# A change to a kernel

A Trainium2 kernel in raw Bass. Each change is traced through the code before it is run; then its result is given, and at the end why.

## The inputs

The reference program's inputs, by name, type and shape:

~~~text
x: float32 [1250, 512]
src: int32 [20000]
dst: int32 [20000]
edge_attr_8: float32 [20000, 8]
edge_type_2: int32 [20000]
edge_weight: float32 [20000]
L0_gnn_weight: float32 [512, 512]
L0_gnn_bias: float32 [512]
L1_gnn_basis1: float32 [30, 512, 512]
L1_gnn_att1: float32 [2, 30]
L1_gnn_gate_w1: float32 [2, 512, 1]
L1_gnn_root1: float32 [512, 512]
L1_gnn_bias1: float32 [512]
L1_gnn_basis2: float32 [30, 512, 512]
L1_gnn_att2: float32 [2, 30]
L1_gnn_gate_w2: float32 [2, 512, 1]
L1_gnn_root2: float32 [512, 512]
L1_gnn_bias2: float32 [512]
L2_gnn_W: float32 [512, 512]
L2_gnn_b: float32 [512]
L3_gnn_Wq: float32 [512, 512]
L3_gnn_bq: float32 [512]
L3_gnn_Wk: float32 [512, 512]
L3_gnn_bk: float32 [512]
L3_gnn_Wv: float32 [512, 512]
L3_gnn_bv: float32 [512]
L3_gnn_Wo: float32 [512, 512]
L3_gnn_bo: float32 [512]
~~~

## The kernel

This version passes the check below. Parts that the changes do not touch are left out, as marked.

~~~python
from contextlib import ExitStack
import concourse.bass as bass
from concourse import mybir
F32 = mybir.dt.float32
F16 = mybir.dt.float16
BF16 = mybir.dt.bfloat16
I32 = mybir.dt.int32
ALU = mybir.AluOpType
ACT = mybir.ActivationFunctionType
AX = mybir.AxisListType
P = 128
NODES = 1250
NT = -(-NODES // P)
NN = NT * P
# ... lines 15 to 18 left out
CH = EDGES // EC
HALF = CH // 2
HEADS = 8
DK = D // HEADS
# ... lines 23 to 32 left out
FIXED = 4
MORE = 2
BIG = 1e30
QUADS = 2
RB = 256
NRB = NN // RB
STEPS = QUADS * NRB * NT
# ... lines 40 to 43 left out
BC = 8
# ... lines 45 to 55 left out
def gnn_resnorm(nc, a, out):
    ctx = ExitStack()
    with ctx:
        def sb(name, shape, dt):
            return ctx.enter_context(nc.sbuf_tensor(name, shape, dt))
        def sem(name):
            return ctx.enter_context(nc.semaphore(name))
        def dram(name, shape, dt):
            return nc.dram_tensor(name, shape, dt, kind="Internal").ap()
        bias_d = dram("bias_d", (DUMP + GC * P, HEADS), F32)
# ... lines 66 to 69 left out
        max_d = dram("max_d", (QUADS, NT * 4, P), F16)
# ... lines 71 to 86 left out
        qkb = sb("qkb", [DK, 2, HEADS], F32)
        w_b = W[:, :, :, :].rearrange("p a b c -> p (a b c)")
        r1 = R1[:, :]
        r1f = R1[:, :].bitcast(F32)
        r2 = R2[:, :]
        r3 = R3[:, :]
        CT = R1[:, :].rearrange("p (r k n) -> p r k n", r=2, k=NT)
        A16 = r2.bitcast(F16).rearrange("p (q k n) -> p q k n", q=2, k=NT)
# ... lines 95 to 111 left out
        key = r3[:, NT * D + 2 * NN:NT * D + 2 * NN + CH]
        o = 0
        def tmp(n):
# ... lines 115 to 117 left out
            return r1f[:, o - n:o]
# ... lines 119 to 149 left out
        SUPS = r1f[:, NT * NN - NT * D:NT * NN].bitcast(F16).rearrange("p (q k f) -> p q k f", q=2, k=NT)
        wst_first = r1f[:, NT * NN // 2 - 4 * D:NT * NN // 2].bitcast(F16).rearrange(
# ... lines 152 to 155 left out
        eq = r2[:, o:o + CH * CW // 2].bitcast(F16).rearrange("p (c w) -> p c w", c=CH)
        o += CH * CW // 2
        valA = r2[:, o:o + CH * MA // 2].bitcast(F16).rearrange("p (c m) -> p c m", m=MA)
        o += CH * MA // 2
        brow = r2[:, o:o + 2 * D].rearrange("p (a n) -> p a n", a=2)
# ... lines 161 to 169 left out
        BASIS_FIRST = [four(r2, NT * NN - (4 - n) * 4 * D) for n in range(4)]
        BASIS_1 = [four(w_b, 0), four(w_b, 4 * D), four(r3, NT * D), four(r3, NT * D + 4 * D)]
        BASIS_2 = [four(r2, 8 * D), four(r2, 12 * D)]
        wst_1 = staged(w_b, 8 * D)
        wst_2 = staged(r2, 16 * D)
# ... lines 175 to 178 left out
        def whole(at):
            return r2[:, at:at + FT * D].rearrange("p (f n) -> p f n", f=FT)
# ... lines 181 to 183 left out
        HT = r2[:, o:o + D]
        o += D
        bhl = r2[:, o:o + BC * HEADS].bitcast(F16).rearrange("p (c m) -> p c m", c=BC)
        o += BC * HEADS
        bramp = r2[:, o:o + GC * EC // 2].bitcast(F16)
        BM = r2[:, 0:GC * BC * EC // 2].bitcast(F16).rearrange("p (c e) -> p c e", c=BC)
        BMW = r2[:, GC * BC * EC // 2:GC * BC * EC].bitcast(F16).rearrange("p (c e) -> p c e", c=BC)
        BK = r2[:, FT * D:FT * D + 2 * BC * EC].rearrange("p (s n) -> p s n", s=2)
        o = FT * D
        def tmp2(n):
# ... lines 194 to 196 left out
            return r2[:, o - n:o]
# ... lines 198 to 204 left out
        o = 2 * HEADS * NN // 2 + NN // 2 + RB
        def kept(n):
# ... lines 207 to 209 left out
            return r2[:, o - n:o]
        attr = kept(CH * HEADS).rearrange("p (c h) -> p c h", h=HEADS)
        idx = kept(CH).bitcast(I32)
        bkey = kept(CH)
        bmax = kept(HEADS)
        bmax1 = kept(1)
        diag8 = kept(HEADS)
        first = kept(BC)
# ... lines 218 to 229 left out
        def halves(region, slot, n):
            return region[0:n, slot * HEADS * NN // 2:(slot + 1) * HEADS * NN // 2].bitcast(F16).rearrange(
                "p (h n) -> p h n", h=HEADS)
        QHH = halves(r2, 0, P)
        QL = halves(r2, 1, DK + 1)
        KHD = halves(r2, 1, P)[DK:P]
        KHL = halves(r3, 0, P)
        KH = halves(r3, 1, DK + 1)
        half = NT * NN // 2
        VA = r1f[:, 0:NT * D].rearrange("p (k h e) -> p k h e", k=NT, h=HEADS)
        o1 = NT * D
        mx = r1f[:, o1:o1 + NT * HEADS].rearrange("p (q k h) -> p q k h", q=QUADS, k=NT)
        mxk = r1f[:, o1 + 80:o1 + 160].rearrange("p (q m) -> p q m", q=QUADS)
        mxT = r1f[:, o1 + 160:o1 + 160 + P].bitcast(F16).rearrange("p (q n) -> p q n", q=QUADS)
        o1 += 160 + P
        mvs = r1f[:, o1:o1 + 2 * NT].rearrange("p (k u) -> p k u", u=2)
        rstds = r1f[:, o1 + 2 * NT:o1 + 3 * NT]
        o1 += 3 * NT
        rden = r1f[:, o1:o1 + QUADS * RB].rearrange("p (q r) -> p q r", q=QUADS)
        assert o1 + QUADS * RB <= half
        nmask = r1f[:, half:2 * half].bitcast(BF16).rearrange("p (i n) -> p i n", i=NT)
        o2 = HEADS * NN
        junk = r2[:, o2:o2 + NN // 2].bitcast(F16)
        negative = r2[0:DK, o2 + NN // 2 + P:o2 + NN // 2 + P + DK // 2].bitcast(F16)
# ... lines 254 to 260 stand in the diff
        PS = ctx.enter_context(nc.psum_tensor("PS", [P, 8, 512], F32))
        def mm_out(b, n, m=P):
            return PS[0:m, b, 0:n]
        edges_in = sem("edges_in")
        brow_zero = sem("brow_zero")
        const = sem("const")
        vs = sem("vs")
        ext_t = sem("ext_t")
        tab_out = sem("tab_out")
        tab_in = sem("tab_in")
        ready = sem("ready")
        b16_made = sem("b16_made")
        zero_made = sem("zero_made")
        zero_out = sem("zero_out")
        own_made = sem("own_made")
        hot_made = sem("hot_made")
        more_made = sem("more_made")
        more_used = sem("more_used")
# ... lines 279 to 354 left out
        qkl_made = sem("qkl_made")
        qk_copied = sem("qk_copied")
        k_copied = sem("k_copied")
        v_done = sem("v_done")
        v_made = sem("v_made")
        mt_done = sem("mt_done")
        nmask_made = sem("nmask_made")
        s_done = sem("s_done")
        s_used = sem("s_used")
        mxk_made = sem("mxk_made")
        mxt_done = sem("mxt_done")
        mx_made = sem("mx_made")
        mx_out = [sem(f"mx_out{q}") for q in range(QUADS)]
        mrow_in = [sem(f"mrow_in{q}") for q in range(QUADS)]
        kone_made = sem("kone_made")
        wo_in = sem("wo_in")
        bias_rd = [sem(f"bias_rd{i}") for i in range(NB)]
        st_done = sem("st_done")
# ... lines 373 to 378 stand in the diff
        y_made = sem("y_made")
        p_done = sem("p_done")
        r_made = sem("r_made")
        stats_made = sem("stats_made")
        std4_made = sem("std4_made")
        out_sem = sem("out_sem")
        block = ctx.enter_context(nc.Block())
        def within(v, least, most):
            return nc.s_assert_within(v, least, most,
                                      skip_runtime_bounds_check_because="made on the chip from chunk numbers")
        def tile_ranges(eng, t4):
            ap = tab[:, bass.ds(t4 * 4, 4)]
            _, vals = nc.values_load_multi_w_load_instructions(ap, engines=(eng.engine,), min_val=0,
                                                                max_val=2 ** 31 - 1)
            ranges = []
            for p in vals:
                first = within((p >> 8) & 255, 0, CH - FIXED - 1)
                end = within(first + (p & 255) + FIXED, FIXED + 1, CH)
                ranges.append((first, end, eng.snap(p >> 16)))
# ... lines 398 to 415 left out
                return [("v", FT + t // 3, t % 3)]
            return []
        def finished(o_, t):
            return [(kind, g) for kind, g, n in portions(o_, t) if n == 2]
        def lessened(o_, t):
            return [6 * (o_ + 1) + n for n, at in enumerate((4, 7, 9, 12, 15, 17)) if at == t and o_ < FT - 1]
        turns = [("q", g) for g in range(6)] + [("v", 0)]
        turns += [w for o_ in range(FT) for t in range(2 * NT) for w in finished(o_, t)] + [("m", 1)]
        turn_bank = [6, 7, 4, 5] + [6 + s % 2 for s in range(4, len(turns))]
        def BANK_OF(kind, g):
            return turn_bank[turns.index((kind, g))]
        def TURNED(i):
            return PS[:, 2 * (i % 2):2 * (i % 2) + 2, :].rearrange("p a b -> p (a b)").bitcast(F16)
        def mixes_of(i):
            return range(min(M0 + 3 * i, MIXES), min(M0 + 3 * i + 3, MIXES))
        def MIXED(m):
            return 2 if m % 2 == 0 else 5 if m < M0 else 0 if m < MIXES else 1
        def bias_at(n):
# ... lines 434 to 439 stand in the diff
        def _(sp):
            sp.dma_start(dcm_i[0:HALF, :, :], a["dst_c"].rearrange("(g c) e -> c g e", g=2)).then_inc(ends_in, 16)
            sp.dma_start(src_i, a["src_t"]).then_inc(edges_in, 16)
            sp.dma_start(dst_i, a["dst_t"]).then_inc(edges_in, 16)
            sp.dma_start(typ_i, a["type_t"]).then_inc(edges_in, 16)
            sp.dma_start(wgt, a["weight_t"]).then_inc(edges_in, 16)
            for i in range(2):
                sp.dma_start(gw[:, i, :, :], a[f"gate_w{i + 1}_t"].rearrange("p (t r) -> p t r", r=RELS)).then_inc(
                    small_in, 16)
            sp.dma_start(qkb[:, 0, :], a["bq_t"]).then_inc(small_in, 16)
            sp.dma_start(qkb[:, 1, :], a["bk_t"]).then_inc(small_in, 16)
            sp.wait_ge(brow_zero, 1)
            for n, name in enumerate(BIASES):
                sp.dma_start(brow[32 * (n % 4):32 * (n % 4) + 2, n // 4, :],
                             a[name].rearrange("(u n) -> u n", u=1).broadcast_to([2, D])).then_inc(small_in, 16)
            def load_basis(m):
                layer, s = divmod(m, MIXES)
                landed = basis2_in[m % 2] if layer else basis_in[m % 4]
# ... lines 458 to 555 left out
            def load_bias(t):
                rb, j = divmod(t, NT)
                n = HEADS * width(rb)
                sp.dma_start(BR[t % NB][:, 0:n], bias_d[0:DUMP, :].rearrange("(c r) h -> c (r h)", r=NN)[
                    j * P:(j + 1) * P, 2 * rb * BW:2 * rb * BW + n]).then_inc(bias_rd[t % NB], 16)
# ... lines 561 to 570 left out
            sp.wait_ge(s_used, NT * HEADS)
            load_bias(2)
            for t in range(NB, NRB * NT):
                sp.wait_ge(p_made, max(n + 1 for n in range(STEPS) if ORDER[n][0] == t - NB))
# ... lines 575 to 581 left out
        def _(pool):
# ... lines 583 to 622 left out
                pool.wait_ge(o_done, 4 + k)
                for n in range(ZE + ZB + 2 * k, ZE + ZB + 2 * k + 2):
                    zeros(n)
            pool.wait_ge(o_done, NT)
            pool.wait_ge(w_in[0], 16 * 4)
            for n in range(ZE + ZB + 8, ZF):
                zeros(n)
            pool.iota(bramp, [[-1, GC * EC]], base=GC * EC, channel_multiplier=0,
                      allow_small_or_imprecise_dtypes=True).then_inc(bramp_made, 1)
            pool.wait_ge(zero_out, 16 * ZF)
            for b in range(BATCHES):
                if b == BATCHES - 1:
                    pool.wait_ge(loops_out, NT)
                    pool.memset(KH[DK:DK + 1, :, :], MSCALE).then_inc(kone_made, 1)
                pool.wait_ge(bsl_made, b + 1)
                for c in range(b * BC, (b + 1) * BC):
                    if c and c % GC == 0:
                        pool.wait_ge(scattered, 16 * c)
# ... lines 641 to 646 stand in the diff
        def _(dve):
            V = nc.vector
            chain = [0]
            def step(ins):
                chain[0] += 1
                ins.then_inc(vs, 1)
                dve.wait_ge(vs, chain[0])
            dve.sem_inc(more_made, CH)
            dve.wait_ge(const, CONST)
            V.tensor_scalar(minus16, ident16[:, :], -1.0, None, ALU.mult).then_inc(minus_made, 1)
            V.memset(fix16[:, 0:96], 0.0)
            V.tensor_tensor(fix16[:, 96:128], ident16[:, 64:96], ident16[:, 96:128], ALU.subtract).then_inc(fix_made, 1)
            step(V.tensor_scalar(jpi[:, 1:2], jpi[:, 0:1], FT - 1, None, ALU.bitwise_and))
            step(V.tensor_copy(jp[:, 0:1], jpi[:, 1:2]))
            V.tensor_scalar(jmask, iota16[:, 0:FT], jp[:, 0:1], None, ALU.is_equal).then_inc(jmask_made, 1)
            V.memset(PS[:, 2, :], 0.0)
            V.memset(PS[:, 5, :], 0.0).then_inc(ps_zero, 1)
            dve.wait_ge(ends_in, 16)
# ... lines 665 to 672 left out
            step(V.tensor_scalar(bound[0:TT, 1:2], pidx[0:TT, :], float(CW), float(CW - 1), ALU.mult, ALU.add))
            step(V.tensor_scalar(ramp[0:TT, :], iota16[0:TT, 0:CH], -1.0, float(CH), ALU.mult, ALU.add))
# ... lines 675 to 681 left out
            step(V.tensor_scalar(lohi[0:TT, 0:1], lohi[0:TT, 0:1], -1.0, float(CH), ALU.mult, ALU.add))
            step(V.tensor_scalar(lohi[0:TT, 0:1], lohi[0:TT, 0:1], float(CH - FIXED - 1), None, ALU.min))
            step(V.tensor_scalar(ramp[0:TT, :], iota16[0:TT, 0:CH], 1.0, None, ALU.add))
            step(V.tensor_tensor(val[0:TT, :], cond[0:TT, :], ramp[0:TT, :], ALU.mult))
            step(V.tensor_reduce(lohi[0:TT, 1:2], val[0:TT, :], AX.X, ALU.max))
            step(V.scalar_tensor_tensor(lohi[0:TT, 1:2], lohi[0:TT, 0:1], float(FIXED + 1), lohi[0:TT, 1:2], ALU.add, ALU.max))
            V.scalar_tensor_tensor(visits[0:TT, :], lohi[0:TT, 1:2], -float(FIXED), lohi[0:TT, 0:1], ALU.add,
# ... lines 689 to 694 left out
            step(V.scalar_tensor_tensor(part_col[0:EC, :], parts[0:EC, :], -float(CW), part_col[0:EC, :], ALU.mult,
                                        ALU.add))
            for test, by in ((ALU.is_lt, -1.0), (ALU.is_ge, 1.0)):
                edge = 0.0 if by < 0 else float(CW)
                step(V.tensor_scalar(over[0:EC, :], part_col[0:EC, :], edge, by, test, ALU.mult))
                step(V.tensor_tensor(parts[0:EC, :], parts[0:EC, :], over[0:EC, :], ALU.add))
                step(V.scalar_tensor_tensor(part_col[0:EC, :], over[0:EC, :], -float(CW), part_col[0:EC, :], ALU.mult,
                                            ALU.add))
            step(V.scalar_tensor_tensor(key[0:EC, :], parts[0:EC, :], float(NN), rowf[0:EC, :], ALU.mult, ALU.add))
# ... lines 704 to 708 left out
            step(V.tensor_tensor(bound[0:TT, 0:1], PS[0:TT, 3, 0:1], lohi[0:TT, 1:2], ALU.subtract))
            step(V.tensor_scalar(bound[0:TT, 0:1], bound[0:TT, 0:1], float(CH), None, ALU.add))
# ... lines 711 to 730 left out
            V.memset(PS[:, 2, NODES - 2 * D:NN - 2 * D], 0.0)
            V.memset(PS[:, 5, NODES - 2 * D:NN - 2 * D], 0.0).then_inc(pad_zero, 1)
            dve.wait_ge(tab_in, 16)
            def make(rng, t4, j):
                lo, hi, off = rng
                def fixed(m):
                    V.tensor_scalar(hot[0:EC, FIXED * (j % 2) + m, 0:NODES], iota16[0:EC, 0:NODES], base[0:EC, bass.ds(t4, 1), j],
                                    key[0:EC, bass.ds(lo + m, 1)], ALU.add, ALU.is_equal).then_inc(hot_made, 1)
                dve.wait_ge(built, t4 * 4 + (j + 1))
                fixed(0)
                with dve.Fori(lo + FIXED, hi) as c:
                    v = c + off
                    dve.wait_ge(more_used, v + 1)
                    V.tensor_scalar(flat(more[0:EC, bass.ds(v & (MORE - 1), 1), 0:NODES]), iota16[0:EC, 0:NODES],
                                    base[0:EC, bass.ds(t4, 1), j], key[0:EC, bass.ds(c, 1)], ALU.add,
# ... lines 746 to 757 left out
            step(V.tensor_reduce(lowrow, ident[:, :].rearrange("p (g u) -> p g u", u=32)[:, :, 1], AX.X, ALU.add))
            step(V.tensor_scalar(lowrow, lowrow, -1.0, None, ALU.mult))
            step(V.tensor_copy(b16[:, :, :], brow))
            V.scalar_tensor_tensor(b16[:, :, :], b16[:, :, :], lowrow, brow, ALU.mult, ALU.add).then_inc(b16_made, 1)
            with dve.Fori(1, NT) as t4:
                windows(t4)
            def turned_low(n, i):
                dve.wait_ge(xth_made, (n - 1) * NT + i + 1)
                V.tensor_tensor(XT16[:, 1, :, i * P:(i + 1) * P],
                                PS[:, 6 + i % 2, :].rearrange("p (a b) -> p a b", a=FT),
# ... lines 768 to 777 left out
            def norm(s, i):
# ... lines 779 to 781 left out
                if s == 3:
                    V.scalar_tensor_tensor(x, z, dis[:, i:i + 1], x, ALU.mult, ALU.add).then_inc(o_used, 1)
                else:
                    V.tensor_tensor(x, z, x, ALU.add).then_inc(o_used, 1)
# ... lines 786 to 810 left out
            for k in range(1, NT):
                z_low(1, k)
                if k == 2:
# ... lines 814 to 816 left out
                    V.scalar_tensor_tensor(bdf[0:HALF, :, :], bdf[0:HALF, :, :], float(NN), bsf[0:HALF, :, :],
                                           ALU.mult, ALU.add).then_inc(keyc_made, 1)
                    V.tensor_copy(bkey[0:EC, :], bdst_t[0:EC, :])
                    step(V.tensor_copy(btf[0:EC, :], bsrc_t[0:EC, :]))
                    V.scalar_tensor_tensor(bkey[0:EC, :], bkey[0:EC, :], float(NN), btf[0:EC, :],
                                           ALU.mult, ALU.add).then_inc(bkey_made, 1)
                if k == 3:
                    V.tensor_reduce(bmax[0:EC, :], attr[0:EC, :, :].rearrange("p c h -> p h c"), AX.X,
                                    ALU.max).then_inc(bmax_made, 1)
                    for e in range(GC):
                        V.tensor_scalar(own_ramp[:, e:e + 1], pidx, -1.0, float((GC - e) * EC), ALU.mult, ALU.add)
                    for e in range(GC):
                        ins = V.tensor_scalar(own_dump[:, e:e + 1], pidx, float(DUMP + e * P), None, ALU.add)
# ... lines 830 to 832 left out
                if k == 5:
                    split_low(0)
                    dve.wait_ge(bmt_done, 1)
                    step(V.tensor_reduce(bmax1[0:HEADS, :], mm_out(7, EC, HEADS), AX.X, ALU.max))
                    V.tensor_scalar(diag8[0:HEADS, :], ident[0:HEADS, 0:HEADS], bmax1[0:HEADS, :], None,
                                    ALU.mult).then_inc(bdiag_made, 1)
                if k == 7:
                    dve.wait_ge(bmb_done, 1)
                    V.tensor_tensor(attr[0:EC, :, :], attr[0:EC, :, :],
                                    PS[0:EC, 6, 0:HEADS].rearrange("p (u h) -> p u h", u=1).broadcast_to(
                                        [EC, CH, HEADS]), ALU.subtract).then_inc(bdiff_made, 1)
            def matched(b, lows=()):
# ... lines 845 to 863 left out
                step(V.tensor_reduce(first[0:EC, :], BMW[0:EC, :, :], AX.X, ALU.max))
                low()
                step(V.tensor_scalar(bhl[0:EC, :, 0:HEADS], attr[0:EC, cs, :], BSCALE, None, ALU.mult))
                V.scalar_tensor_tensor(bhl[0:EC, :, HEADS:], attr[0:EC, cs, :], BSCALE, bhl[0:EC, :, 0:HEADS],
                                       ALU.mult, ALU.subtract).then_inc(bhl_made, 1)
                V.tensor_tensor(notrep[0:EC, :].rearrange("p (g i) -> p g i", i=GC),
                                first[0:EC, :].rearrange("p (g i) -> p g i", i=GC),
# ... lines 871 to 877 left out
                step(V.tensor_tensor(idx[0:EC, cs], moved[0:EC, :], bkey[0:EC, cs], ALU.add))
                low()
            def summed_low(b):
                cs = slice(b * BC, (b + 1) * BC)
                dve.wait_ge(bsh_made, b + 1)
                V.tensor_tensor(attr[0:EC, cs, :],
                                PS[0:EC, 0, 0:16 * BC].rearrange("p (c m) -> p c m", c=BC)[:, :, HEADS:],
                                attr[0:EC, cs, :], ALU.add).then_inc(bsl_made, 1)
# ... lines 886 to 898 left out
            def summed_counts(i):
                dve.wait_ge(o_done, 2 * NT + i + 1)
                cols = slice(i * P, (i + 1) * P)
                step(V.tensor_tensor(CT[:, 0, :, cols], CT[:, 0, :, cols], CT[:, 1, :, cols], ALU.add))
                blk = CT[:, 0, i, cols]
                V.tensor_tensor(blk, blk, ident16[:, :], ALU.add).then_inc(csum_made, 1)
# ... lines 905 to 914 left out
            V.tensor_copy(degs, PS[:, 3, 32:32 + NT]).then_inc(deg_copied, 1)
# ... lines 916 to 940 left out
            def row_max(idx):
# ... lines 942 to 944 left out
                V.tensor_tensor_reduce(out=junk[:, 0:NODES],
                                       in0=PS[:, b0:b0 + 3, :].rearrange("p a b -> p (a b)")[:, 0:NODES],
                                       in1=nmask[:, i, 0:NODES], scale=1.0, scalar=-3e38, op0=ALU.add, op1=ALU.max,
# ... lines 948 to 952 left out
            def max_turned(q):
                dve.wait_ge(mxt_done, q + 1)
                V.tensor_scalar(mxT[0:NT * 4, q, :], mm_out(BANK_OF("m", q), P, NT * 4), -1.0 / MSCALE, None, ALU.mult).then_inc(
                    mx_made, 1)
            for i in range(NT):
                neighbours(i)
            dve.wait_ge(nmask_made, NT)
            for o_ in range(FT):
                for t in range(2 * NT):
                    if o_ == 2 and t == 0:
                        max_kept(0)
                    row_max(o_ * 2 * NT + t)
                    if o_ == FT - 1 and t == 1:
                        max_turned(0)
            max_kept(1)
            max_turned(1)
            def weigh(n):
                t, q = ORDER[n]
# ... lines 971 to 982 stand in the diff
                V.tensor_scalar(rden[:, :, 0:w], PS[:, 6, :].rearrange("p (q r) -> p q r", q=QUADS)[:, :, 0:w], 1e-30,
                                None, ALU.max).then_inc(den_read, 1)
            def inverted(rb, q, half):
                lo, hi = half * RB // 2, min((half + 1) * RB // 2, width(rb))
                dve.wait_ge(den_read, rb + 1)
                V.reciprocal(rden[:, q, lo:hi], rden[:, q, lo:hi]).then_inc(rden_made, 1)
            def divided(rb, q):
                n = rb * QUADS + q
                dve.wait_ge(rden_made, 2 * (n + 1))
                w = width(rb)
                y = yT[:, 2 * q:2 * q + 2, rb * RB:rb * RB + w]
                dve.wait_ge(y_read, n + 1)
                V.tensor_tensor(y, y, rden[:, q, 0:w].rearrange("p (u r) -> p u r", u=1).broadcast_to([P, 2, w]),
                                ALU.mult).then_inc(y_made, 1)
            def residual(i):
                dve.wait_ge(p_done, i + 1)
                V.tensor_tensor(X[:, i, :], mm_out(7, D), X[:, i, :], ALU.add).then_inc(r_made, 1)
                dve.wait_ge(r_made, i + 1)
                step(V.bn_stats(bns, X[:, i, :]))
                V.bn_aggr(mvs[:, i, :], bns).then_inc(stats_made, 1)
            def normalised(k, lo, hi):
                dve.wait_ge(std4_made, k + 1)
                step(V.reciprocal(rstds[:, lo:hi], rstds[:, lo:hi]))
                for i in range(lo, hi):
                    V.tensor_scalar(X[:, i, :], X[:, i, :], mvs[:, i, 0:1], rstds[:, i:i + 1], ALU.subtract,
                                    ALU.mult).then_inc(x_made, 1)
# ... lines 1009 to 1023 stand in the diff
                    inverted(NRB - 1, q, half)
                divided(NRB - 1, q)
            normalised(0, 0, 2 * (NRB - 1))
            for i in range(2 * (NRB - 1), NT):
                residual(i)
            normalised(1, 2 * (NRB - 1), NT)
        @block.scalar
        def _(act):
            S = nc.scalar
            for i in range(2):
                act.dma_start(attin[0:BJ, RELS * i:RELS * (i + 1)], a[f"att{i + 1}_r"]).then_inc(att_in, 16)
            for i in range(2):
                lo, hi = i * NT // 2, (i + 1) * NT // 2
                act.dma_start(XTP[:, lo:hi, :, :].rearrange("p k f n -> p (k f n)"),
                              a["xt"][:, lo * D:hi * D]).then_inc(xtp_in[i], 16)
                if i == 0:
                    act.dma_start(W0P.rearrange("p f n -> p (f n)"), a["W0"]).then_inc(w0_in, 16)
# ... lines 1041 to 1047 left out
            for i in range(2 * RELS):
                ins = S.activation(attbd[0:BJ, i // RELS, i % RELS, :], jmask[0:BJ, :], ACT.Copy,
# ... lines 1050 to 1058 left out
            def first_high(i):
                act.wait_ge(sup_done, i + 1)
                S.activation(SUPS[:, 0, i, :], mm_out(6 + i % 2, D), ACT.Copy).then_inc(suph_made, 1)
            def first_low(i):
                act.wait_ge(sup_less, i + 1)
                S.activation(SUPS[:, 1, i, :], mm_out(6 + i % 2, D), ACT.Copy).then_inc(sup_made, 1)
            def first_mix_high(m):
# ... lines 1066 to 1068 left out
                S.activation(WST(m)[:, m % 2, 0, :], mm_out(MIXED(m), D), ACT.Copy).then_inc(wh_made, 1)
            def first_mix_low(m):
                act.wait_ge(w_less, m + 1)
                S.activation(WST(m)[:, m % 2, 1, :], mm_out(MIXED(m), D), ACT.Copy).then_inc(wl_made, 1)
# ... lines 1073 to 1087 left out
            with act.Fori(0, NT) as t4:
                for j in range(4):
                    act.wait_ge(built, t4 * 4 + (j + 3))
                    act.wait_ge(stored[j], t4 * 48 + 48)
                    banks = PS[:, 3 * (j % 2):3 * (j % 2) + 3, :].rearrange("p a b -> p (a b)")
                    S.activation(stage16[:, j, :], banks[:, 0:NN], ACT.Copy).then_inc(copied, 1)
                    act.wait_ge(fixed_up, t4 * 4 + (j + 1))
                    S.activation(flat(A16[32 * j:32 * j + 32, 1, bass.ds(t4, 1), :]), banks[96:128, 0:NN],
# ... lines 1096 to 1099 left out
            def transposed(n, i):
                act.wait_ge(xt_done, (n - 1) * NT + i + 1)
                S.activation(XT16[:, 0, :, i * P:(i + 1) * P],
                             PS[:, 6 + i % 2, :].rearrange("p (a b) -> p a b", a=FT), ACT.Copy).then_inc(xth_made, 1)
            def mixed_high(m):
# ... lines 1105 to 1108 left out
                S.activation(WST(m)[:, h, 0, :], mm_out(MIXED(m), D), ACT.Copy).then_inc(wh_made, 1)
                if h == 0 and m % MIXES and m != M0:
                    mix_stored(g - 1)
            def split_high(n):
# ... lines 1113 to 1122 left out
                S.activation(W16[:, slot, 0, :, :], src, ACT.Copy).then_inc(w16h_made, 1)
            def deviation(s, i):
                act.wait_ge(var_made, NORMS[s] * NT + i + 1)
                S.activation(std, mv[:, 1:2], ACT.Sqrt, bias=eps).then_inc(std_made, 1)
            def gates_opened(layer, lo, hi):
# ... lines 1128 to 1130 left out
                S.activation(gate[:, lo:hi, :].rearrange("p a b -> p (a b)"), PS[:, 3, RELS * lo:RELS * hi],
                             ACT.Sigmoid).then_inc(gate_made, 1)
                act.wait_ge(gate_made, 2 * layer + 1 + (lo > 0))
            def z_high(s, k):
                for r in range(ZRELS[s]):
# ... lines 1136 to 1138 left out
                    S.activation(Z[:, r, 0, k, :], mm_out(zi % 2, D), ACT.Copy, scale=scale).then_inc(zh_made, 1)
# ... lines 1140 to 1153 left out
            for k in range(2, NT):
# ... lines 1155 to 1157 left out
                if k == 7:
                    act.wait_ge(bdiff_made, 1)
                    S.activation(attr[0:EC, :, :], attr[0:EC, :, :], ACT.Exp).then_inc(bexp_made, 1)
            def hidden(i):
# ... lines 1162 to 1164 left out
                S.activation(HT, mm_out(4 + i % 2, D), ACT.Relu).then_inc(h_made, 1)
            def summed_high(b):
                act.wait_ge(bsum_done, b + 1)
                S.activation(attr[0:EC, b * BC:(b + 1) * BC, :],
                             PS[0:EC, 0, 0:16 * BC].rearrange("p (c m) -> p c m", c=BC)[:, :, 0:HEADS],
# ... lines 1170 to 1198 left out
            S.activation(dis, degs, ACT.Sqrt).then_inc(dis_sqrt, 1)
# ... lines 1200 to 1214 left out
            def high_part(g):
# ... lines 1216 to 1218 left out
                for e in range(2):
                    h = 2 * o_ + e
                    ins = S.activation((QHH, KHL)[which][0:DK, h, lo:hi],
                                       PS[DK * e:DK * (e + 1), BANK_OF("q", g), 0:hi - lo],
                                       ACT.Identity, bias=qkb[:, which, h:h + 1])
                ins.then_inc(qkh_made, 1)
            def low_part(g):
# ... lines 1226 to 1228 left out
                for e in range(2):
                    h = 2 * o_ + e
                    low = KHL[DK:P, h, lo:hi] if which else QL[0:DK, h, lo:hi]
                    ins = S.activation(low, PS[DK * e:DK * (e + 1), BANK_OF("q", g), 0:hi - lo], ACT.Identity,
                                       bias=qkb[:, which, h:h + 1])
                ins.then_inc(qkl_made, 1)
            def value(i):
                act.wait_ge(v_done, i + 1)
                S.activation(VA[:, i, :, :].rearrange("p h e -> p (h e)"), mm_out(BANK_OF("v", i), D),
# ... lines 1238 to 1243 left out
            value(0)
            for o_ in range(FT):
                for t in range(2 * NT):
                    for g in lessened(o_, t):
                        low_part(g)
                    for kind, g in finished(o_, t):
                        if kind == "q":
                            high_part(g)
                        elif kind == "v":
                            value(g)
            act.wait_ge(s_used, NT * HEADS)
            def y_kept(rb, q):
                n = rb * QUADS + q
                act.wait_ge(pv_done, QUADS * NT * rb + QUADS * (NT - 1) + q + 1)
                w = width(rb)
                S.activation(yT[:, 2 * q:2 * q + 2, rb * RB:rb * RB + w],
                             PS[:, 4 + q, :].rearrange("p (e r) -> p e r", e=2)[:, :, 0:w], ACT.Copy).then_inc(y_read, 1)
# ... lines 1261 to 1270 stand in the diff
                    y_kept(rb - 1, m)
            for q in range(QUADS):
                y_kept(NRB - 1, q)
            def deviations(k, lo, hi):
                act.wait_ge(stats_made, hi)
                S.activation(rstds[:, lo:hi], mvs[:, lo:hi, 1], ACT.Sqrt, bias=eps).then_inc(std4_made, 1)
            deviations(0, 0, 2 * (NRB - 1))
            deviations(1, 2 * (NRB - 1), NT)
        @block.tensor
        def _(pe):
            T = nc.tensor
            pe.wait_ge(const, CONST)
            pe.wait_ge(ready, 1)
            T.matmul(mm_out(0, 4 * HALF, TT), ones[0:HALF, 0:TT], diag4[0:HALF, :, :].rearrange("p a b -> p (a b)"),
                     start=True, stop=True).then_inc(ext_t, 1)
            def mix(m):
                layer = m // MIXES
# ... lines 1288 to 1293 left out
                for c in range(4):
                    ins = T.matmul(PS[32 * c:32 * c + RELS * FT, MIXED(m), :],
                                   attbd[0:BJ, layer, :, :].rearrange("p r j -> p (r j)"),
                                   BASIS(m)[0:BJ, c, :], start=True, stop=True, skip_group_check=True)
                ins.then_inc(w_done, 1)
            def first_mix_less(m):
                pe.wait_ge(wh_made, m + 1)
                T.matmul(mm_out(MIXED(m), D), minus16[:, :], WST(m)[:, m % 2, 0, :], start=False, stop=True,
                         skip_group_check=True).then_inc(w_less, 1)
            def first_support(i):
# ... lines 1304 to 1307 left out
                for f in range(FT):
                    ins = T.matmul(mm_out(6 + i % 2, D), XTP[:, i, f, :], W0P[:, f, :], start=f == 0, stop=f == FT - 1)
                ins.then_inc(sup_done, 1)
            def first_less(i):
                pe.wait_ge(suph_made, i + 1)
                T.matmul(mm_out(6 + i % 2, D), minus16[:, :], SUPS[:, 0, i, :], start=False, stop=True,
                         skip_group_check=True).then_inc(sup_less, 1)
            pe.wait_ge(w0_in, 16)
            pe.wait_ge(minus_made, 1)
            for i in range(NT + 1):
                if i < NT:
                    first_support(i)
                if i == 1:
                    pe.wait_ge(ready, 2)
                    T.matmul(mm_out(3, 1, TT), upper[0:TT, :], visits[0:TT, :], start=True, stop=True).then_inc(ext_t, 1)
# ... lines 1323 to 1336 left out
            def fix(t4, j):
                pe.wait_ge(copied, t4 * 4 + (j + 1))
                for b, (p0, p1) in enumerate(REAL):
                    ins = T.matmul(mm_out(3 * (j % 2) + b, p1 - p0), fix16[:, :], stage16[:, j, p0:p1], start=False,
                                   stop=True, skip_group_check=True)
                ins.then_inc(fixed_up, 1)
            def build(rng, j, t4, first):
                lo, hi, off = rng
                def visit(c, hots, first):
                    for b, (p0, p1) in enumerate(REAL):
                        ins = T.matmul(mm_out(3 * (j % 2) + b, p1 - p0),
                                       own[0:EC, bass.ds(c, 1), :, :].rearrange("p c m w -> p (c m w)"),
                                       hots(p0, p1), start=first, stop=True, skip_group_check=True)
# ... lines 1350 to 1362 left out
                elif not first:
# ... lines 1364 to 1375 left out
            def turn(n, i):
# ... lines 1377 to 1382 left out
                for f in range(FT):
                    src = HT[:, f * P:(f + 1) * P] if n == 2 else X[:, i, f * P:(f + 1) * P]
                    ins = T.transpose(PS[:, 6 + i % 2, f * P:(f + 1) * P], src, ident[:, :])
                ins.then_inc(xt_done, 1)
            def gates(layer, i):
# ... lines 1388 to 1392 left out
                for n, (p, q) in enumerate(THREE):
                    for f in range(FT):
                        ins = T.matmul(PS[:, 3, RELS * i:RELS * (i + 1)], XT16[:, p, f, i * P:(i + 1) * P],
                                       gw16[:, q, layer, f, :], start=n == 0 and f == 0, stop=n == 2 and f == FT - 1)
                ins.then_inc(gate_done, 1)
            def z_tile(s, k):
                pe.wait_ge(xt_made, (s - 1) * NT + k + 1)
                for r in range(ZRELS[s]):
# ... lines 1401 to 1405 left out
                    if s == 3:
                        bias, one = bias_at(3)
                        terms.append((one, bias))
                    for n, (lhs, rhs) in enumerate(terms):
                        ins = T.matmul(mm_out(zi % 2, D), lhs, rhs, start=n == 0, stop=n == len(terms) - 1)
                    ins.then_inc(zz_done, 1)
            def out_tile(s, i, mixes=()):
# ... lines 1413 to 1419 left out
                bias, one = bias_at(s)
                if s == 0:
                    terms = [(A16[:, p, k, rows], SUP[:, q, k, :]) for p, q in THREE for k in range(NT)]
                    terms.append((one, bias))
                elif s == 3:
                    terms = [(CT[:, 0, k, rows], Z[:, 0, q, k, :]) for k in range(NT) for q in range(2)]
                else:
                    terms = [(XT16[:, p, f, rows], W16[:, 2, q, f, :]) for p, q in THREE for f in range(FT)]
                    terms.append((one, bias))
# ... lines 1429 to 1431 left out
                for n, (lhs, rhs) in enumerate(terms):
                    ins = T.matmul(mm_out(4 + i % 2, D), lhs, rhs, start=n == 0, stop=n == len(terms) - 1)
# ... lines 1434 to 1456 left out
            for k in range(2, NT):
                z_tile(1, k)
                if k == 4:
                    pe.wait_ge(bmax_made, 1)
                    T.transpose(mm_out(7, EC, HEADS), bmax[0:EC, :], ident[0:EC, 0:EC]).then_inc(bmt_done, 1)
                if k == 6:
                    pe.wait_ge(bdiag_made, 1)
                    T.matmul(mm_out(6, HEADS, EC), ones[0:HEADS, 0:EC], diag8[0:HEADS, :], start=True,
                             stop=True).then_inc(bmb_done, 1)
            def summed(b):
# ... lines 1467 to 1469 left out
                for c in range(BC):
                    for i in range(GC):
                        ins = T.matmul(PS[0:EC, 0, 16 * c:16 * c + 16],
# ... lines 1473 to 1495 left out
            def degrees(i):
                pe.wait_ge(csum_made, i + 1)
                for k in range(NT):
                    ins = T.matmul(PS[:, 3, 32 + i:33 + i], CT[:, 0, k, i * P:(i + 1) * P], ones16[:, 0:1],
# ... lines 1500 to 1531 left out
            def turn_free(kind, g):
                s = turns.index((kind, g))
                held = [r for r in range(s) if turn_bank[r] == turn_bank[s]]
                if held:
                    last, n = turns[held[-1]]
                    if last == "q":
                        pe.wait_ge(qkl_made, n + 1)
                    elif last == "v":
# ... lines 1540 to 1542 left out
            def queries_keys(g, n):
# ... lines 1544 to 1548 left out
                for f in range(FT):
                    ins = T.matmul(mm_out(BANK_OF("q", g), hi - lo), W16[:, 1 + which, q, f, o_ * P:(o_ + 1) * P],
# ... lines 1551 to 1556 left out
            def less_high(g):
# ... lines 1558 to 1560 left out
                for e in range(2):
                    ins = T.matmul(PS[DK * e:DK * (e + 1), BANK_OF("q", g), 0:hi - lo], negative,
                                   (QHH, KHL)[which][0:DK, 2 * o_ + e, lo:hi], start=False, stop=True,
                                   skip_group_check=True)
                ins.then_inc(ql_done, 1)
            def values(i, n):
# ... lines 1567 to 1570 left out
                for f in range(FT):
                    T.matmul(mm_out(bank, D), XT16[:, p, f, i * P:(i + 1) * P], W16[:, 0, q, f, :],
                             start=n == 0 and f == 0, stop=False)
                if n == 2:
                    bias, one = bias_at(4)
                    T.matmul(mm_out(bank, D), one, bias, start=False, stop=True).then_inc(v_done, 1)
            def neighbours(i):
                if i >= 2:
                    pe.wait_ge(nmask_made, i - 1)
                for k in range(NT):
                    ins = T.transpose(TURNED(i)[:, k * P:(k + 1) * P], CT[:, 0, k, i * P:(i + 1) * P], ident16[:, :])
                ins.then_inc(mt_done, 1)
            def max_scores(idx):
# ... lines 1584 to 1589 left out
                for b, (lo, hi) in enumerate(REAL):
                    queries, keys = lower if (idx + b) % 2 else upper
                    ins = T.matmul(mm_out(3 * (idx % 2) + b, hi - lo), queries, keys[:, lo:hi], start=True, stop=True)
                ins.then_inc(s_done, 1)
            def max_turned(q):
                turn_free("m", q)
                pe.wait_ge(mxk_made, q + 1)
                T.transpose(mm_out(BANK_OF("m", q), P, NT * 4), mxk[:, q, :], ident[:, :]).then_inc(mxt_done, 1)
# ... lines 1598 to 1603 left out
            for g in range(6):
                less_high(g)
                neighbours(g + 2)
                if g in (0, 2, 3):
                    queries_keys_whole(3 + (0, 2, 3).index(g))
# ... lines 1609 to 1628 left out
            def scores(n):
                t, q = ORDER[n]
# ... lines 1631 to 1633 left out
                if n in (0, NB):
                    pe.wait_ge(mrow_in[q], 16)
                if n < 2:
                    pe.wait_ge(s_used, NT * HEADS - 1 + n)
                w = width(rb)
                cols = slice(rb * RB, rb * RB + w)
                for i in range(4):
                    h = 4 * q + i
                    for k, (key, query) in enumerate(((KHL, QHH), (KH, QL))):
                        ins = T.matmul(PS[:, 2 * (n % 2) + i // 2, (i % 2) * RB:(i % 2) * RB + w],
                                       key[:, h, j * P:(j + 1) * P], query[:, h, cols], start=k == 0, stop=k == 1)
                ins.then_inc(st_done, 1)
            def weighted(n):
                t, q = ORDER[n]
                rb, j = divmod(t, NT)
                w = width(rb)
                pe.wait_ge(p_made, n + 1)
                if j == 0 and rb:
# ... lines 1652 to 1667 stand in the diff
                    pe.wait_ge(r_made, i)
                for t in range(FT):
                    T.matmul(mm_out(7, D), yT[:, t, i * P:(i + 1) * P], Wo[:, t, :], start=t == 0, stop=False)
                bias, one = bias_at(5)
                T.matmul(mm_out(7, D), one, bias, start=False, stop=True).then_inc(p_done, 1)
            pe.wait_ge(kone_made, 1)
            pe.wait_ge(k_copied, 16 * FT)
            pe.wait_ge(qkl_made, 6 * FT)
            scores(0)
            max_turned(1)
            scores(1)
            pe.wait_ge(v_made, NT)
            pe.wait_ge(mx_made, 2)
            for n in range(STEPS):
# ... lines 1682 to 1692 stand in the diff
    import numpy as np
    import concourse.bacc as bacc
    from concourse.bass_utils import run_bass_kernel_spmd
    nc = bacc.Bacc("TRN2", target_bir_lowering=False, num_devices=1)
    i = {k: np.asarray(v) for k, v in inputs.items()}
    def tiles(w):
        return w.reshape(FT, P, D).transpose(1, 0, 2).reshape(P, FT * D)
    def rows(v):
        return np.concatenate([v, np.zeros((P - v.shape[0],) + v.shape[1:], v.dtype)])
    nodes = np.concatenate([i["x"], np.zeros((NN - NODES, D), i["x"].dtype)]).reshape(NT, P, D)
    laid = {
        "x": nodes.transpose(1, 0, 2).reshape(P, NT * D),
        "xt": nodes.reshape(NT, P, FT, P).transpose(3, 0, 2, 1).reshape(P, NT * D),
        "src_t": rows(i["src"].reshape(CH, EC).T),
        "dst_t": rows(i["dst"].reshape(CH, EC).T),
        "dst_c": i["dst"].reshape(CH, EC),
        "src_c": i["src"].reshape(CH, EC),
        "type_t": rows(i["edge_type_2"].reshape(CH, EC).T),
        "weight_t": rows(i["edge_weight"].reshape(CH, EC).T),
        "attr_t": rows(i["edge_attr_8"].reshape(CH, EC, HEADS).transpose(1, 0, 2)),
        "W0": tiles(i["L0_gnn_weight"]),
        "b0": i["L0_gnn_bias"],
        "W2": tiles(i["L2_gnn_W"].T),
        "b2": i["L2_gnn_b"],
        "bq_t": i["L3_gnn_bq"].reshape(HEADS, DK).T,
        "bk_t": i["L3_gnn_bk"].reshape(HEADS, DK).T,
# ... lines 1719 to 1724 left out
    for n in (1, 2):
        basis = i[f"L1_gnn_basis{n}"].reshape(BASES, FT, MIXES, 4, D).transpose(0, 1, 2, 3, 4).reshape(BJ, MIXES, 4 * D)
        laid[f"basis{n}_s"] = rows(basis).transpose(1, 0, 2)
        laid[f"att{n}_r"] = np.repeat(i[f"L1_gnn_att{n}"].T, FT, axis=0)
# ... lines 1729 to 1739 left out
~~~

## The check

Each version is built for the chip and then run in the instruction-level simulator with its race detector on. The run must end, and the outputs must be finite and agree with the reference within bounds. A version can fail by a data race, a semaphore race, a deadlock, NaN or inf, wrong values, a read of memory that it has not written, or a refusal by the build. The simulator fills memory that was never written with NaN and refuses most reads of bytes that still belong to an earlier tile. The race detector takes semaphore waits and drains, with what follows from them, as order. Queue order serves between TensorE's matmuls and transposes, except in the row-tile case below; on another engine it does not order a compute instruction's write after an earlier compute instruction's read, whatever the distance. It also counts as data races, when nothing orders them, two engines on one PSUM bank and 32-partition quadrant, reads included; two matmuls from different row tiles of one tiling mode into one bank and quadrant; and two Pool instructions in which different Q7 cores both read or both write the same 16 partitions, the cores being counted from each operand's start partition. A wait on an engine's compute instruction covers its earlier compute instructions. Most reads of SBUF or PSUM bytes last written under another tensor's name are refused, padding included.

## Change 1, to the kernel above

~~~diff
--- before.py
+++ after.py
@@ -254,7 +254,9 @@
         yT = XT
         BW = 4 * RB
         BR = [w_b[:, 0:2 * BW], w_b[:, 2 * BW:4 * BW], r1f[:, half:half + 2 * BW]]
-        ER = r1f[:, half + 2 * BW:half + 6 * BW].rearrange("p (s n) -> p s n", s=4)
+        ERS = [r1f[:, half + (2 + n) * BW:half + (3 + n) * BW] for n in range(4)]
+        ERS += [r2[:, HEADS * NN + n * BW:HEADS * NN + (n + 1) * BW] for n in range(2)]
+        NE = len(ERS)
         assert 6 * BW <= half
         NB = len(BR)
         Wo = W[:, 2, :, :]
@@ -373,6 +375,8 @@
         e_made = sem("e_made")
         p_made = sem("p_made")
         pv_done = sem("pv_done")
+        summed_up = [sem(f"summed_up{k}") for k in range(4)]
+        den_done = sem("den_done")
         den_read = sem("den_read")
         rden_made = sem("rden_made")
         y_read = sem("y_read")
@@ -434,6 +438,12 @@
             return b16[32 * (n % 4):32 * (n % 4) + 2, n // 4, :], ones16[32 * (n % 4):32 * (n % 4) + 2, :]
         ORDER = [(t, q) for q in range(QUADS) for t in range(NB)]
         ORDER += [(t, q) for t in range(NB, NRB * NT) for q in range(QUADS)]
+        PAIRS = sorted(((ORDER.index((rb * NT + 2 * p, q)), ORDER.index((rb * NT + 2 * p + 1, q)))
+                        for rb in range(NRB) for p in range(NT // 2) for q in range(QUADS)
+                        if (rb, p, q) != (0, 1, 0) and (rb, p) != (NRB - 1, NT // 2 - 1)), key=lambda pair: pair[1])
+        def pair_added(k):
+            return summed_up[k % 4], 16 * (k // 4 + 1)
+        SINGLE = [n for n in range(STEPS) if not any(n in pair for pair in PAIRS)]
         def width(rb):
             return min(RB, NODES - rb * RB)
         @block.sync
@@ -641,6 +651,10 @@
                     pool.indirect_dma_start(bias_d, bass.IndirectOffsetOnAxis(ap=idx[:, c:c + 1], axis=0),
                                             attr[:, c, :], None, bounds_check=DUMP + GC * P - 1, oob_is_err=True,
                                             compute_op=ALU.add).then_inc(scattered, 16)
+            for n, last in PAIRS:
+                pool.wait_ge(p_made, last + 1)
+                pool.wait_ge(pv_done, n + 1)
+                pool.dma_start(ERS[n % NE], ERS[last % NE], accum_op=ALU.add).then_inc(pair_added(PAIRS.index((n, last)))[0], 16)
         CONST = 12
         SMALL_LOADS = 4 + len(BIASES)
         @block.vector
@@ -971,12 +985,15 @@
                 dve.wait_ge(e_made, n + 1)
                 dve.wait_ge(bias_rd[t % NB], 16 * (t // NB + 1))
                 w = width(t // NT)
-                p = ER[:, n % 4, :].rearrange("p (h r) -> p h r", h=4)[:, :, 0:w]
+                p = ERS[n % NE].rearrange("p (h r) -> p h r", h=4)[:, :, 0:w]
                 V.scalar_tensor_tensor(p, p, BIG,
                                        BR[t % NB].rearrange("p (r h) -> p h r", h=HEADS)[:, 4 * q:4 * q + 4, 0:w],
                                        ALU.min, ALU.mult).then_inc(p_made, 1)
             def denominators(rb):
-                dve.wait_ge(pv_done, QUADS * NT * (rb + 1))
+                if rb < NRB - 1:
+                    dve.wait_ge(den_done, QUADS * NT // 2 * (rb + 1) - 1)
+                else:
+                    dve.wait_ge(pv_done, STEPS)
                 if rb:
                     dve.wait_ge(y_made, QUADS * rb)
                 w = width(rb)
@@ -1009,15 +1026,15 @@
             for n in range(STEPS):
                 rb, m = divmod(n, QUADS * NT)
                 weigh(n)
-                if rb and m == 0:
+                if rb and m == 3:
                     denominators(rb - 1)
-                if rb and m in (1, 2, 4, 5):
+                if rb and m in (4, 5, 7, 8):
                     half = (m - 1) % 3
-                    inverted(rb - 1, m // 4, half)
-                if rb and m in (3, 6):
-                    divided(rb - 1, m // 6)
-                if rb and m in (9, 15):
-                    residual(2 * (rb - 1) + (m == 15))
+                    inverted(rb - 1, m // 7, half)
+                if rb and m in (6, 9):
+                    divided(rb - 1, m // 9)
+                if rb and m in (13, 19):
+                    residual(2 * (rb - 1) + (m == 19))
             denominators(NRB - 1)
             for q in range(QUADS):
                 for half in range(2):
@@ -1261,10 +1278,15 @@
             for n in range(STEPS):
                 rb, m = divmod(n, QUADS * NT)
                 act.wait_ge(st_done, n + 1)
-                if n >= 4:
-                    act.wait_ge(pv_done, n - 3)
+                if n >= NE:
+                    act.wait_ge(pv_done, n - NE + 1)
+                    for k, (one, last) in enumerate(PAIRS):
+                        if one == n - NE:
+                            act.wait_ge(den_done, k + 1)
+                        if last == n - NE:
+                            act.wait_ge(*pair_added(k))
                 w = width(rb)
-                S.activation(ER[:, n % 4, :].rearrange("p (h r) -> p h r", h=4)[:, :, 0:w],
+                S.activation(ERS[n % NE].rearrange("p (h r) -> p h r", h=4)[:, :, 0:w],
                              PS[:, 2 * (n % 2):2 * (n % 2) + 2, :].rearrange("p a (e r) -> p (a e) r", e=2)[:, :, 0:w],
                              ACT.Exp, scale=DK ** -0.5).then_inc(e_made, 1)
                 if rb and m in (0, 1):
@@ -1652,16 +1674,26 @@
                     pe.wait_ge(y_read, QUADS * (rb - 1) + q + 1)
                 for e in range(2):
                     for i in range(4):
-                        T.matmul(PS[32 * i:32 * i + 32, 4 + q, e * RB:e * RB + w],
-                                 VA[:, j, 4 * q + i, 32 * e:32 * e + 32], ER[:, n % 4, i * RB:i * RB + w],
+                        ins = T.matmul(PS[32 * i:32 * i + 32, 4 + q, e * RB:e * RB + w],
+                                 VA[:, j, 4 * q + i, 32 * e:32 * e + 32], ERS[n % NE][:, i * RB:i * RB + w],
                                  start=j == 0 and e == 0, stop=j == NT - 1, skip_group_check=True)
-                if j == 0 and rb:
-                    pe.wait_ge(den_read, rb)
+                if n in SINGLE:
+                    ins = denominator(n, n == SINGLE[0], j == NT - 1)
+                ins.then_inc(pv_done, 1)
+            def denominator(n, first, last):
+                t, q = ORDER[n]
+                w = width(t // NT)
                 for i in range(4):
                     ins = T.matmul(PS[32 * i:32 * i + 32, 6, q * RB:q * RB + w], ones[:, 0:32],
-                                   ER[:, n % 4, i * RB:i * RB + w],
-                                   start=j == 0 and q == 0, stop=j == NT - 1, skip_group_check=True)
-                ins.then_inc(pv_done, 1)
+                                   ERS[n % NE][:, i * RB:i * RB + w], start=first, stop=last, skip_group_check=True)
+                return ins
+            def paired(k):
+                n, last = PAIRS[k]
+                (t, q), rb = ORDER[n], ORDER[n][0] // NT
+                pe.wait_ge(*pair_added(k))
+                if t % NT == 0 and rb:
+                    pe.wait_ge(den_read, rb)
+                denominator(n, rb > 0 and t % NT == 0 and q == 0, t % NT == NT - 2).then_inc(den_done, 1)
             def projected(i):
                 pe.wait_ge(y_made, QUADS * (i // 2 + 1))
                 if i:
@@ -1682,11 +1714,14 @@
                 rb, m = divmod(n, QUADS * NT)
                 if n + 2 < STEPS:
                     scores(n + 2)
+                for k, (one, last) in enumerate(PAIRS):
+                    if last == n - 2:
+                        paired(k)
                 weighted(n)
                 if n == QUADS * NT:
                     pe.wait_ge(wo_in, 16)
-                if rb and m in (8, 14):
-                    projected(2 * (rb - 1) + (m == 14))
+                if rb and m in (11, 17):
+                    projected(2 * (rb - 1) + (m == 17))
             for i in range(2 * (NRB - 1), NT):
                 projected(i)
 def kernel(**inputs):
~~~

### Trace

1. The hunks, in order.
- ER (four slots in r1f) becomes list ERS of six: four in r1f, two at `r2[:, HEADS * NN + n * BW:...]`. NE = 6.
- New semaphores: `summed_up[0..3]`, `den_done`.
- PAIRS, `pair_added`, SINGLE are added.
- Pool gains one accumulating DMA per pair, slot `last` into slot `n`.
- DVE: `weigh` uses ERS; `denominators` waits `den_done`, or `pv_done` at the end. The m schedule moves from 0..15 to 3..19.
- ACT: the slot reuse waits change.
- PE: `weighted` drops the denominator matmuls except for SINGLE; `denominator` and `paired` write bank 6. `projected` moves to m = 11 and 17.

2. Sizes. NT = 10, NN = 1280, NRB = 5, STEPS = 100, BW = 1024, half = 6400. The first four slots cover half+2048 to half+6144, the same words as the old ER, within `assert 6 * BW <= half`. The new slots are r2 words 10240..11264 and 11264..12288. A16 fills r2 with NT*NN = 12800 words, so they fit. QHH and QL end at 10240, so live queries are clear.

3. Do the r2 slots hit live data? `junk` is 10240..10880, `negative` is 11008..11040, and `kept` starts at 11136 with attr. The first write to slot 4 is ACT at n = 4, after `st_done` 5. PE issues scores(4) in iteration 2, after weighted(1), which waits `p_made` 2. That follows DVE's row maxima (junk) in its queue with their completion through `s_used`, which ACT waits for at NT*HEADS. `negative` is read by less_high, and PE waits `qkl_made` 6*FT before scoring. attr is the source of the scatters; weigh(0) waits `bias_rd`, whose load reads the scattered bias table. The SP wait for the scatters stands in left-out lines, but a load of that table needs it. Whatever holds words 10880..11008 is also left out. After the first write to slot 4, nothing printed but the ring's own users reads r2 above 10240, and `bias_at(5)` reads b16. The name R2 is unchanged.

4. PAIRS by hand. ORDER starts (0,0),(1,0),(2,0),(0,1),(1,1),(2,1), then index 2t+q. For rb 0: (0,1), (3,4), (5,7), (8,10), (9,11), (12,14), (13,15), (16,18), (17,19). The pair (2,6) is excluded. Nine pairs. Each of rb 1..3 gives ten, (20r+4p+q, that+2). rb 4 gives eight. The total is 47. SINGLE = 2, 6, 96, 97, 98, 99. Every step is counted once.

5. Is the Pool DMA legal and ordered? The Trainium skill's DMA page puts accumulation on GpSimd only, which this is; both sides are fp32 in SBUF. Before it, `p_made >= last+1` gives both products, and `pv_done >= n+1` says weighted(n) has read slot n before it is altered. weighted(last) may read slot last at the same time, and both are reads. Slots for (8,10) are 2 and 4, and for (9,11) 3 and 5: disjoint in flight.

6. Slot reuse. ACT at n waits `pv_done` n-5, which covers step n-6. If n-6 is a first member it waits `den_done` k+1, and PE issues that after `pair_added(k)`. If it is a second member it waits `pair_added(k)`. n = 6: den_done 1. n = 7: summed_up[0] at 16. n = 8: step 2 is single, and its `pv_done` sits on the last denominator matmul. n = 11: first member 5, den_done 3. n = 26: first member 20, den_done 10. All readers and the accumulating writer are covered; DVE inherits this through `e_made`.

7. Last block, w = 226. ACT and DVE write 226 of 256 columns per head, yet the DMA adds all 1024. Are the other 30 unwritten? Every slot was filled at width 256 in rb 0, steps 0..5, so they hold finite old values. Their repeated sums grow through a few additions and PE reads only `0:w`. Their last writer, DVE or an earlier DMA, is ordered by steps 5 and 6. No NaN.

8. Semaphores shared by DMAs k and k+4. The skill warns that two in flight on one semaphore mix counts. k = 2 has last 7 and k = 6 has last 15, a gap of 8; others have 8 or 10. DMA k+4 needs `p_made` last+9 in terms of k's last, hence `st_done` for step last+8, which PE issues in iteration last+6. PE waited for DMA k at iteration last+2. So they never overlap. ACT's wait at step last+6 is also before that `p_made`. Counts 16*(k//4+1) agree. No semaphore race.

9. PSUM bank 6. In rb 0 is the first denominator the one with start? weighted(0) and weighted(1) have none; the pair with last 1 runs at PE iteration 3, and weighted(2) at iteration 2 uses start True. It clears the bits over bank 6 in each of four quadrants, so q = 1 at columns 256..511 later overwrites first, then adds. Pairs in rb 0 use start False. In rb r, pair (20r, 20r+2) at iteration 20r+4 starts with q = 0, and the q = 1 pair follows at 20r+5. Old block pairs end at iteration 20r+1. `den_read >= rb` comes before the start, so DVE's read of bank 6 is finished. All these matmuls have K = 128, so no row tile differs.

10. DVE's reading of bank 6. For rb 0 it waits `den_done` 9, which is pair (17,19); singles 2 and 6 are earlier on PE and covered. rb 1..3 wait 19, 29, 39, matching. rb 4 waits `pv_done` 100; pairs with last 94 and 95 run at iterations 96 and 97, before weighted(98) and weighted(99). Complete. No PE write to bank 6 is possible between the count and `den_read`.

11. Deadlock at the block edge? ACT 23 needs den_done 9, PE iteration 21, which needs only `p_made` 20 and `pv_done` 18 through Pool. DVE then does weigh(23) and denominators(0). PE iteration 24 issues scores(26), then waits `den_read` 1. ACT 26 waits den_done 10, given by that same iteration. At the start, ACT 6 needs PE iteration 3, which needs scores(5) and DMA 0 only. scores(n+2) precedes paired each time, and the step waited for is always older. No cycle is found.

12. The m schedule. m = 4, 5 give q 0 with halves 0, 1; m = 7, 8 give q 1 with halves 0, 1 ((6)%3 = 0, (7)%3 = 1). divided: m = 6 gives q 0, m = 9 gives q 1. `rden_made` 2(n+1) agrees. Projection at m = 11 needs `y_made` from m = 9. DVE's residual at 13 needs that projection, and PE issues it after weighted(31), without needing step 33. The projection at 17 needs `r_made` from 13, and residual 19 follows. rden is rewritten at the next m = 3, after `y_made`.

13. Remaining: y_kept still waits `pv_done` 20rb+18+q+1, and value matmuls precede each increment. `ins` is defined in `weighted`. Five more semaphores join a list partly left out; the total cannot be formed.

14. Forecast: no fault was found. The riskiest new access is the Pool DMA changing slot n in place while PE and ACT use the ring; `pool.wait_ge(pv_done, n + 1)` with ACT's `den_done` and `pair_added` waits closes it. What remains open is the unprinted use of r2 above 10880 and the semaphore count. The version is expected to pass.

Verdict before the run: it passes the check (chance of passing: 82 in 100).

### Result

The version passed the check. It also gave the right result on a Trainium2 chip.

## Why change 1 passed

A near version failed with a semaphore race:

~~~text
SemaphoreRace: PE (I-11339) waits for semaphore $233 summed_up1 >= 16, which can be met by Pool (I-1243) (incremented it to 16) and also by Pool (I-1249) (incremented it to 32): on hardware the wait may pass after either.
~~~

From that version to this one:

~~~diff
--- before.py
+++ after.py
@@ -376,5 +376,5 @@
         p_made = sem("p_made")
         pv_done = sem("pv_done")
-        summed_up = [sem(f"summed_up{q}") for q in range(QUADS)]
+        summed_up = [sem(f"summed_up{k}") for k in range(4)]
         den_done = sem("den_done")
         den_read = sem("den_read")
@@ -441,8 +441,7 @@
         PAIRS = sorted(((ORDER.index((rb * NT + 2 * p, q)), ORDER.index((rb * NT + 2 * p + 1, q)))
                         for rb in range(NRB) for p in range(NT // 2) for q in range(QUADS)
-                        if (rb, p) != (NRB - 1, NT // 2 - 1)), key=lambda pair: pair[1])
+                        if (rb, p, q) != (0, 1, 0) and (rb, p) != (NRB - 1, NT // 2 - 1)), key=lambda pair: pair[1])
         def pair_added(k):
-            q = ORDER[PAIRS[k][0]][1]
-            return summed_up[q], 16 * sum(ORDER[n][1] == q for n, last in PAIRS[0:k + 1])
+            return summed_up[k % 4], 16 * (k // 4 + 1)
         SINGLE = [n for n in range(STEPS) if not any(n in pair for pair in PAIRS)]
         def width(rb):
@@ -656,5 +655,5 @@
                 pool.wait_ge(p_made, last + 1)
                 pool.wait_ge(pv_done, n + 1)
-                pool.dma_start(ERS[n % NE], ERS[last % NE], accum_op=ALU.add).then_inc(summed_up[ORDER[n][1]], 16)
+                pool.dma_start(ERS[n % NE], ERS[last % NE], accum_op=ALU.add).then_inc(pair_added(PAIRS.index((n, last)))[0], 16)
         CONST = 12
         SMALL_LOADS = 4 + len(BIASES)
@@ -993,5 +992,5 @@
             def denominators(rb):
                 if rb < NRB - 1:
-                    dve.wait_ge(den_done, QUADS * NT // 2 * (rb + 1))
+                    dve.wait_ge(den_done, QUADS * NT // 2 * (rb + 1) - 1)
                 else:
                     dve.wait_ge(pv_done, STEPS)
@@ -1680,5 +1679,5 @@
                                  start=j == 0 and e == 0, stop=j == NT - 1, skip_group_check=True)
                 if n in SINGLE:
-                    ins = denominator(n, False, j == NT - 1)
+                    ins = denominator(n, n == SINGLE[0], j == NT - 1)
                 ins.then_inc(pv_done, 1)
             def denominator(n, first, last):
@@ -1695,5 +1694,5 @@
                 if t % NT == 0 and rb:
                     pe.wait_ge(den_read, rb)
-                denominator(n, t % NT == 0 and q == 0, t % NT == NT - 2).then_inc(den_done, 1)
+                denominator(n, rb > 0 and t % NT == 0 and q == 0, t % NT == NT - 2).then_inc(den_done, 1)
             def projected(i):
                 pe.wait_ge(y_made, QUADS * (i // 2 + 1))
~~~

The easiest place to break is the count on the pair DMAs' semaphores. Pool does not wait for one DMA before issuing the next, so an exact count needs each waiter to pass, or the DMAs it counts to complete, before the next DMA on that semaphore can start.

In the near version `summed_up[q]` served one head group. For q = 1 the first two pairs are (3, 4) and (5, 7), which raise it to 16 and 32, the values in the message. The second DMA needs `p_made` 8 and `pv_done` 6. PE supplies its part of both by iteration 5 (`scores(7)`, `weighted(5)`), but waits for 16 only in iteration 6. Nothing orders that wait, or the first DMA's completion, before the second DMA.

Now `summed_up[k % 4]` puts at least 8 steps between two uses: lasts 7 and 15, or 1 and 11. DMA k+4 needs the scores of step last+8, which PE issues in iteration last+6, after its wait in iteration last+2. ACT's wait, before step last+6, precedes them too.

The message states the rule. The Trainium skill's DMA page says two DMAs in flight on one semaphore can satisfy a wait early. Leaving out (2, 6) likely also avoids a hang (not run): ACT 8 would wait for a sum that PE issues after `scores(10)`, whose own wait is left out.

The trace in hindsight. The forecast was right. Step 8 decided it: lasts 7 and 15, iterations last+2 and last+6, and ACT at last+6 all recount correctly. Step 6's reuse waits and step 9's single `start` at step 2 hold as well.

Step 11 is false in "needs only `p_made` 20 and `pv_done` 18": PE's iteration 21 follows `weighted(20)`, which waits for `p_made` 21 and, for the new block, `y_read`. ACT reaches both without step 23, so no cycle follows. The same step's "needs scores(5) and DMA 0 only" is false in the same way: PE's iteration 3 follows `weighted(2)`, which waits for `p_made` 3. That needs only steps 0 to 2, which ACT passes before its step 6, so again no cycle follows.

Steps 3 and 13 left open the holder of r2 words 10880 to 11008, the wait for the scatters and the semaphore total. The pass settles these for the build and the simulator, and the correct chip result agrees. Step 11 also leaned on the left-out waits in `scores`.

To carry over. When several DMAs issued without waiting for each other share a semaphore, check for each exact wait that the next DMA on that semaphore needs something produced only after every waiter has passed or after the DMAs it counts have completed. Count this from the pair list in issue order, including its irregular start.
